# A change to a kernel

A Trainium2 kernel in raw Bass. Each change is traced through the code before it is run; then its result is given, and at the end why.

## The inputs

From the reference program:

~~~python
kernel_name = 'mk_flamingo_gated_d1_seqx_r4_e9f7d0'
~~~

The reference program's inputs, by name, type and shape:

~~~text
x: float32 [4, 512, 256]
ctx_1024: float32 [4, 512, 256]
mask_Bx1xSxS2_ik1: int32 [4, 1, 512, 512]
g_xattn: float32 [1]
g_ffn: float32 [1]
L0_xattn_adj: float32 [512, 512]
L0_xattn_Wq: float32 [256, 256]
L0_xattn_bq: float32 [256]
L0_xattn_Wk: float32 [256, 256]
L0_xattn_bk: float32 [256]
L0_xattn_Wv: float32 [256, 256]
L0_xattn_bv: float32 [256]
L0_xattn_Wo: float32 [256, 256]
L0_xattn_bo: float32 [256]
L0_ffn_gate_w: float32 [8, 256]
L0_ffn_w1: float32 [8, 256, 1024]
L0_ffn_b1: float32 [8, 1024]
L0_ffn_w2: float32 [8, 1024, 256]
L0_ffn_b2: float32 [8, 256]
~~~

## The kernel

This version passes the check below. Parts that the changes do not touch are left out, as marked.

~~~python
from contextlib import ExitStack
import concourse.bass as bass
from concourse import mybir
ALU = mybir.AluOpType
ACT = mybir.ActivationFunctionType
AX = mybir.AxisListType
F32 = mybir.dt.float32
BF16 = mybir.dt.bfloat16
I32 = mybir.dt.int32
ds = bass.ds
P = 128
EPS = 1e-5
# ... lines 13 to 15 left out
PAIRS = sum(K_PARTS)
def build(nc, x, ctx_in, mask, g_xattn, g_ffn, adj, Wq, bq, Wk, bk, Wv, bv, Wo, bo,
          gate_w, w1, b1, w2, b2, out):
    B, S, E = x.shape
    X, _, DFF = w1.shape
    D = P // PAIRS
    H = E // D
    QT = S // P
    EC = E // P
    FC = DFF // P
# ... lines 26 to 30 left out
    EARLY = -(-(KNOWN - X * (P - 1)) // P)
# ... lines 32 to 43 left out
    TILES = GROUPS * TPG
    HALF = S // QH
    VW = 32
    EX = E + X
    HALF_ORDER = (0, 2, 1, 3)
    NQ = P // (HG * D)
    assert (D, H, E, S, NQ) == (16, 16, 256, 512, 2)
    NB = 6
    NS = 3
    NTB = 2
# ... lines 54 to 67 left out
    def before(n, bufs):
        t = n % TILES
        if t >= bufs:
            return n - bufs
        if n < TILES:
# ... lines 73 to 79 stand in the diff
    TAIL_A = [(15, "heads", 0), (18, "heads", 1), (23, "turn", 0), (25, "turn", 1), (29, "out", 0),
              (33, "out", 1), (51, "rank", 0)]
    USES = sorted([(10, "values", 0), (11, "values", 1)] + TAIL_A
                  + [(12, "gate x", 0), (13, "next x", 0), (14, "next x", 1), (17, "next ctx", 0), (19, "next ctx", 1),
                     (20, "next q", 0), (26, "next k", 0), (30, "next q", 1), (35, "next k", 1)]
                  + [(45, "heads", 2), (46, "heads", 3), (50, "turn", 2), (52, "turn", 3), (53, "out", 2),
                     (56, "out", 3)], key=lambda use: use[0])
    LAST_USES = sorted([(10, "values", 0), (11, "values", 1), (12, "gate x", 0), (13, "heads", 0), (14, "heads", 1), (16, "turn", 0),
# ... lines 88 to 93 left out
    NEXT_USES = [(k, w, a) for k, w, a in USES if w.startswith("next")]
# ... lines 95 to 100 left out
    CAST_STEPS = {n + VE_QK_AT + 1: (i, w, a) for i, (n, w, a) in enumerate(USES)
                  if w in ("next q", "next k")}
    SPLIT_STEPS = {n + 1: use for n, use in CAST_STEPS.items()}
    SLOT_STEPS, SCATTERED_STEP = ((54, 59, 62, 67), (41, 43, 46, 47)), (73, 60)
    TABLE_STEPS = (41, 42, 43, 44, 45, 48, 49, 50, 51, 52, 65, 66)
    INDEX_STEP, NORMED_STEPS = TILES - 5, (TILES - 5, TILES - 2)
    ABS_STEPS = {29: 0, 34: 1, 40: 2, 45: 3}
# ... lines 108 to 114 stand in the diff
    assert PER % 2 == 0 and len(NEXT_USES) == NEXT
    def at_step(uses, n):
        return [(i, w, a) for i, (k, w, a) in enumerate(uses) if k == n]
    def ready(b, i):
        return b * PER + (PRE + i + 1)
    def free(b, i):
        return b * (PER // 2) + (PRE + i) // 2
    def first_next(j):
        return FIRST_NEXT + j - PRE
    def setup_at(what):
        return PRO.index(what) - PRE
    with ExitStack() as st:
        def sb(name, shape, dt=F32):
            return st.enter_context(nc.sbuf_tensor(name, shape, dt))
        def sem(name):
            return st.enter_context(nc.semaphore(name))
# ... lines 131 to 139 left out
        vals = sb("vals", [P, QT, H, VW])
# ... lines 141 to 152 left out
        woT = sb("woT", [P, EC, EX])
        minus_half = sb("minus_half", [P, QT])
        ident = sb("ident", [P, P])
# ... lines 156 to 161 left out
        rowsp = early[0:2 * EC, 4 * E + P:5 * E].rearrange("c (g d h) -> c g d h", g=NQ, d=D)
        colsm = sb("colsm", [P, X * FC + 4])
        gateT = sb("gateT", [P, EC, VW])
        gm = sb("gm", [P, 2])
        xgs = sb("xgs", [P, P])
        xg = sb("xg", [P, QT, X])
# ... lines 168 to 173 stand in the diff
        b1c = colsm[:, 0:X * FC]
        bqc = colsm[:, X * FC:X * FC + EC]
        bkc = colsm[:, X * FC + EC:X * FC + 2 * EC]
        rows = sb("rows", [P, 2, EX + E])
# ... lines 178 to 183 stand in the diff
        hT = adjm[:].rearrange("p t s -> p (t s)").rearrange("p (u c t) -> p u c t", u=2, c=FC)
        xgT = xT[:].rearrange("p k (u t) -> p u k t", u=4)[:, 0:2]
        orow = cT[:, 0].rearrange("p (u e) -> p u e", u=2)
# ... lines 187 to 226 left out
        bank = [st.enter_context(nc.psum_tensor(f"bank{i}", [P, 512], F32)) for i in range(8)]
        sc_bank, tr_bank, pv_bank, sp_bank = bank[0:NS], bank[NS:NS + NTB], bank[5], bank[6:8]
# ... lines 229 to 238 left out
        (s_small, s_gatew, s_bcast, s_x, s_ctx, s_mask, s_const, s_m, s_stat, s_mv, s_rstd,
         s_xn, s_p0, s_rest, s_p1, s_parts, s_stack, s_adjm, s_penal, s_v, s_score,
         s_xT, s_masked, s_shact, s_shpool, s_trans, s_cact, s_abs, s_pv, s_osb, s_tg, s_vinit) = [
            sem(n) for n in (
                "small", "gatew", "bcast", "x", "ctx", "mask", "const", "m", "stat", "mv",
                "rstd", "xn", "p0", "rest", "p1", "parts", "stack", "adjm", "penal", "v",
                "score", "xT", "masked", "shact", "shpool", "trans", "cact", "abs", "pv", "osb", "tg", "vinit")]
        s_wraw = [sem(f"wraw{w}") for w in range(4)]
        s_waited = [sem("waited0"), sem("waited1")]
# ... lines 248 to 253 stand in the diff
        s_eps, t_eps, s_half = sem("eps"), sem("t_eps"), sem("half")
        s_md = [sem("md0"), sem("md1")]
        (t_rinv, t_attn, t_atT, t_x1, t_stat, t_mv, t_rstd, t_row, t_rowfree, r_dve, t_ones) = [
            sem("t_" + n) for n in (
                "rinv", "attn", "atT", "x1", "stat", "mv", "rstd", "row", "rowfree", "r_dve", "ones")]
        (r_exp, r_sub, r_oh, r_pair, r_scat, r_free, r_ids, r_init, r_eid, r_w2,
         r_b2, r_mx, r_st, r_wt) = [sem("r_" + n) for n in (
             "exp", "sub", "oh", "pair", "scat", "free", "ids", "init", "eid",
             "w2", "b2", "mx", "st", "wt")]
        r_slots = [sem("r_slots0"), sem("r_slots1")]
        (f_xt, f_xgT, f_h, f_hT, f_y, f_tmp, f_out, f_gi) = [
            sem("f_" + n) for n in ("xt", "xgT", "h", "hT", "y", "tmp", "out", "gi")]
        e_dve, e_eid, e_slots, e_idx = (sem("e_" + n) for n in ("dve", "eid", "slots", "idx"))
        e_w1 = [sem(f"e_w1{u}") for u in range(len(ew1))]
        e_row, e_x1 = ([sem(f"e_{n}{u}") for u in range(EROWS)] for n in ("row", "x1"))
        e_sc = [sem(f"e_sc{u}") for u in range(EOUT)]
        f_w1 = [sem("f_w1_0"), sem("f_w1_1")]
        f_row = [sem("f_row0"), sem("f_row1")]
        f_x1 = [sem("f_x1_0"), sem("f_x1_1")]
        f_sc = [sem("f_sc0"), sem("f_sc1")]
# ... lines 274 to 282 left out
        def wait_apart(eng, s, value):
            eng.wait_ge(s, value)
            eng.sem_inc(s_waited[eng is nc.vector], 1)
# ... lines 286 to 306 left out
        def _(sp):
# ... lines 308 to 323 left out
            for dst, src in ((bvb[:], bv), (bob[:, 0:E], bo)):
                sp.dma_start(dst, src.rearrange("(o e) -> o e", o=1).to_broadcast([P, E])).then_inc(s_bcast, 16)
            for n, g in enumerate((g_xattn, g_ffn)):
                sp.dma_start(gr[:, n:n + 1], g.rearrange("(o e) -> o e", o=1).to_broadcast([P, 1])).then_inc(s_bcast, 16)
# ... lines 328 to 455 left out
        def _(po):
            po.memset(ident[:], 0.0).then_inc(s_const, 1)
# ... lines 458 to 464 left out
            po.memset(vals[:], 0.0).then_inc(s_vinit, 1)
            def norm(b):
                wait_apart(po, s_mv, b * QT + QT)
                po.tensor_scalar(mv[:, :, 1], mv[:, :, 1], EPS, None, ALU.add).then_inc(s_eps, 1)
# ... lines 469 to 474 left out
            po.wait_ge(s_vinit, 1)
            po.memset(vals[:, :, :, D:D + 1], 1.0).then_inc(s_vinit, 1)
# ... lines 477 to 495 left out
            po.memset(live[:, 1:], 1.0).then_inc(s_const, 1)
            po.memset(dead[:, 0:1], 1e6).then_inc(s_const, 1)
# ... lines 498 to 503 stand in the diff
            for d in (x1_d, xn_d):
                po.dma_start(d[TOK:TOK + 1, :], zrow).then_inc(r_fill, 16)
            def mask(b, qt):
                wait_apart(po, s_penal, b * QT + qt + 1)
                po.tensor_tensor(adjm[:, qt], adjr[:, qt], maski[:, qt].bitcast(F32), ALU.subtract
                                 ).then_inc(s_adjm, 1)
            def cast(b, i, t, m):
                wait_apart(po, s_md[i % 2], free(b, i) + 1)
                po.tensor_copy(parts[:, t, 1, m], rest[:]).then_inc(s_p1, 1)
            def split(t, m, nxt):
                po.wait_ge(s_p1, nxt * 4 + (2 * m + t + 1))
                po.tensor_tensor(parts[:, t, 2, m], rest[:], parts[:, t, 1, m], ALU.subtract).then_inc(s_parts, 1)
# ... lines 516 to 519 left out
            def tail_rstd(b, k):
                u = k % 2
                wait_apart(po, t_mv, b * 4 + k + 1)
                po.tensor_scalar(mv2[:, u, 1:2], mv2[:, u, 1:2], EPS, None, ALU.add).then_inc(t_eps, 1)
# ... lines 524 to 529 left out
                if b < B:
                    if k == 0:
                        wait_apart(po, t_xg, b + 1)
                    po.tensor_copy(xres[:, u, E:], xg[:, k]).then_inc(t_xe, 1)
# ... lines 534 to 543 left out
            def slots_written(b):
                po.wait_ge(r_scat, b * (16 * QT) + 16 * QT)
                po.sem_inc(r_free, 1)
# ... lines 547 to 677 left out
        def _(pe):
            def bank_free(b, i):
                k = PRE + i
                if b > 0 or k >= 2:
                    pe.wait_ge(s_md[k % 2], free(b, i))
                return sp_bank[k % 2]
            pe.wait_ge(s_const, 3)
            def turn_w(w, i):
                pe.wait_ge(s_wraw[w], 16)
                o = bank_free(0, i)
                for k in range(EC):
                    for m in range(EC):
                        mm = pe.transpose(o[:, k * E + m * P:k * E + (m + 1) * P],
# ... lines 691 to 704 left out
            pe.transpose(o[:, nr:nr + nq], rowsp.rearrange("c g d h -> c (g d h)"), ident[0:nq, 0:nq]).then_inc(s_m, 1)
            def turn_in(b, i, src, k):
                o = bank_free(b, i)
                for t in range(QT):
                    mm = pe.transpose(o[:, t * P:(t + 1) * P], src[:, t, k * P:(k + 1) * P], ident[:])
                mm.then_inc(s_m, 1)
            def project(b, i, w, src, m, k):
                o = bank_free(b, i) if k == 0 else sp_bank[i % 2]
                mm = pe.matmul(o[:], wT[:, w, k, m * P:(m + 1) * P], src[:, k],
                               start=k == 0, stop=k == EC - 1)
                if k == EC - 1:
                    mm.then_inc(s_m, 1)
# ... lines 717 to 738 left out
            def values(b, i, h):
                o = bank_free(b, i)
                for t in range(2):
                    for k in range(EC):
                        mm = pe.matmul(o[:, t * E:(t + 1) * E], cT[:, k, (2 * h + t) * P:(2 * h + t + 1) * P],
                                       wT[:, 2, k], start=k == 0, stop=k == EC - 1)
                mm.then_inc(s_m, 1)
            def tail_use(b, i, what, k):
                if what == "rank":
# ... lines 748 to 755 left out
                    for t in range(t0, t1 - 1):
                        for t2 in range(t + 1, t1):
                            mm = pe.matmul(o[:, t2 * X:(t2 + 1) * X], ones[:], onehot[:, t], start=False,
                                           stop=t == t1 - 2)
                    mm.then_inc(s_m, 1)
                    return
                if what == "gate x":
                    o = bank_free(b, i)
                    for c in range(EC):
                        for t in range(QT):
                            mm = pe.matmul(o[VW * t:VW * (t + 1), 0:P], gateT[:, c], xT[:, c, t * P:(t + 1) * P],
                                           start=c == 0, stop=c == EC - 1)
                    mm.then_inc(s_m, 1)
                    return
                u = k % 2
                if what == "heads":
                    o = bank_free(b, i)
                    for a in range(NG):
                        mm = pe.transpose(o[:, a * P:(a + 1) * P], o_sb[:, a, int(k < 2), u * P:(u + 1) * P],
                                          ident[:])
                if what == "turn":
                    pe.wait_ge(t_attn, b * 4 + k + 1)
                    o = bank_free(b, i)
                    for c in range(EC):
                        mm = pe.transpose(o[:, c * P:(c + 1) * P], attn[:, u, c * P:(c + 1) * P], ident[:])
                if what == "out":
                    pe.wait_ge(t_atT, b * 4 + k + 1)
                    o = bank_free(b, i)
# ... lines 784 to 791 stand in the diff
                m = n % TILES % NS
                if before(n, NS) is not None:
# ... lines 794 to 797 left out
            def transposes(b, n):
# ... lines 799 to 805 left out
                for c in range(QT):
                    mm = pe.transpose(tr_bank[n % NTB][:, c * P:(c + 1) * P], prob[:, n % TILES % NB, c * P:(c + 1) * P],
                                      ident[:])
                mm.then_inc(s_trans, 1)
            def weigh(b, g, c):
# ... lines 811 to 814 left out
                for j in range(HG):
                    mm = pe.matmul(pv_bank[32 * j:32 * j + 32, (g % 2) * HALF:(g % 2 + 1) * HALF],
                                   vals[:, c, hg * HG + j, :], pt[:, g % 2, c, j, :],
                                   start=c == 0, stop=c == QT - 1)
                if c == QT - 1:
                    mm.then_inc(s_pv, 1)
            def step(b, n, uses, last=False):
# ... lines 822 to 829 left out
                if n >= LP + TPG and (n - LP) % TPG in (0, 2):
                    g, c = divmod(n - LP - TPG, TPG)
                    if g == 0 and c == 0:
                        pe.wait_ge(s_v, b * 2 + 2)
# ... lines 834 to 838 left out
                for i, what, k in at_step(uses, n):
                    if what == "heads" and k == 2:
                        pe.wait_ge(s_osb, b * GROUPS + (NG + 2))
                    if what == "values":
                        values(b, i, k)
                    elif what.startswith("next"):
# ... lines 845 to 856 left out
            for n in range(LAG):
                step(0, n, USES)
                if n < LT:
# ... lines 860 to 867 stand in the diff
                    for k in range(EC):
                        mm = pe.transpose(o[:, k * VW:(k + 1) * VW], gate_r[:, k * P:(k + 1) * P], ident[0:VW, 0:VW])
                    mm.then_inc(s_m, 1)
                if n == FOLD_STEP:
                    gate = setup_at("gate")
                    pe.wait_ge(s_md[gate % 2], free(0, gate) + 1)
# ... lines 874 to 878 left out
                    pe.matmul(pv_bank[:, EC * X:(EC + 1) * X], xgs[0:VW], ident[0:VW, 0:X], start=True, stop=True
                              ).then_inc(s_wog, 1)
# ... lines 881 to 883 left out
            def early_turn(s):
                pe.wait_ge(e_row[s % EROWS], 16 * (s // EROWS + 1))
                for k in range(EC):
                    mm = pe.transpose(xg_bank(s % 2)[:, k * P:(k + 1) * P],
                                      erow[s % EROWS][1][:, k * P:(k + 1) * P], ident[:])
                mm.then_inc(f_xt, 1)
            def early_hidden(s, half):
# ... lines 891 to 895 left out
                for c in range(half * FC // 2, (half + 1) * FC // 2):
                    for k in range(EC):
                        mm = pe.matmul(h_bank(u, c), ew1[w][:, k, c * P:(c + 1) * P], xgT[:, u, k],
                                       start=k == 0, stop=k == EC - 1)
                    mm.then_inc(f_h, 1)
# ... lines 901 to 904 left out
            def early_y(s, half):
                u = s % 2
                e = pe.value_load(eid[0:1, s:s + 1], min_val=0, max_val=X - 1)
                if half == 0:
                    pe.wait_ge(f_tmp, (1, 3, 3, 3, 4)[s])
                    if s in (2, 3):
                        pe.wait_ge(s_md[s % 2], tail_free(("out", 1) if s == 2 else ("rank", 1)))
                    pe.wait_ge(r_w2, 16 * X)
                for c in range(half * FC // 2, (half + 1) * FC // 2):
                    pe.wait_ge(f_hT, s * FC + c + 1)
                    w = w2s[:, ds(e, 1), c, :].rearrange("p x e -> p (x e)")
                    mm = pe.matmul(early_y_bank(s), hT[:, u, c], w, start=c == 0, stop=c == FC - 1)
                if half == 1:
                    mm.then_inc(f_y, 1)
            def last_tail(what, k):
                tail_use(B, LAST_TAIL.index((what, k)) + LAST_SHIFT, what, k)
# ... lines 921 to 948 left out
            def turn_rows(i, v):
                pe.wait_ge(f_row[v], i * 16 + 16)
                for k in range(EC):
                    mm = pe.transpose(xg_bank((v + EARLY) % 2)[:, k * P:(k + 1) * P], rows[:, v, EX + k * P:EX + (k + 1) * P],
# ... lines 953 to 964 left out
            def expert(j, i, v, last=False):
# ... lines 966 to 969 left out
                for c in range(FC):
                    for k in range(EC):
                        mm = pe.matmul(h_bank(u, c), w1s[:, v, k, c * P:(c + 1) * P], xgT[:, u, k],
                                       start=k == 0, stop=k == EC - 1)
                    mm.then_inc(f_h, 1)
# ... lines 975 to 977 left out
                for c in range(FC):
                    pe.wait_ge(f_hT, j * FC + (EARLY * FC + c + 1))
                    mm = pe.matmul(y_bank(u), hT[:, u, c],
                                   w2s[:, ds(e, 1), c, :].rearrange("p x e -> p (x e)"),
                                   start=c == 0, stop=c == FC - 1)
                mm.then_inc(f_y, 1)
# ... lines 984 to 991 left out
        def _(act):
            def turned_w(w, i):
                act.wait_ge(s_m, ready(0, i))
                act.activation(wT[:, w] if w < 3 else woT[:, :, 0:E],
                               sp_bank[i % 2][:].rearrange("p (k f) -> p k f", k=EC), ACT.Copy,
                               ).then_inc(s_md[i % 2], 1)
            def turned_heads(w, i):
                act.wait_ge(s_m, ready(0, i))
                act.activation(wT[:, w].rearrange("p k (g d h) -> p (k g) h d", g=E // (HG * D), d=D),
                               sp_bank[i % 2][:].rearrange("p (g h d) -> p g h d", h=HG, d=D), ACT.Copy,
                               scale=float(D) ** -0.5 if w == 0 else 1.0).then_inc(s_md[i % 2], 1)
            turned_heads(0, setup_at("Wq"))
            act.wait_ge(s_small, 48)
            act.activation(rowsp.rearrange("c g d h -> c g h d"), rowsq.rearrange("c (g h d) -> c g h d", h=HG, d=D),
                           ACT.Copy).then_inc(s_perm, 1)
            turned_heads(1, setup_at("Wk"))
            small = setup_at("small")
            act.wait_ge(s_m, ready(0, small))
            act.activation(colsm[:], sp_bank[small % 2][:, 0:X * FC + 2 * EC], ACT.Copy).then_inc(s_tg, 1)
            act.wait_ge(s_tg, 1)
            act.activation(bqc, bqc, ACT.Copy, scale=float(D) ** -0.5).then_inc(s_md[small % 2], 1)
            act.wait_ge(s_md[small % 2], free(0, small) + 1)
            def next_use(b, i, what, k, nxt):
                o = sp_bank[i % 2]
                act.wait_ge(s_m, ready(b, i))
                if what in ("next x", "next ctx"):
                    dst = xT if what == "next x" else cT
                    act.activation(dst[:, k], o[:], ACT.Copy).then_inc(s_xT, 1)
                    act.wait_ge(s_xT, nxt * 4 + (1 if what == "next x" else 3) + k)
                    act.sem_inc(s_md[i % 2], 1)
                else:
                    t = int(what == "next k")
# ... lines 1024 to 1028 left out
                    act.activation(parts[:, t, 0, k], o[:], ACT.Identity,
                                   bias=(bqc, bkc)[t][:, k:k + 1]).then_inc(s_p0, 1)
            def tail_use(b, i, what, k):
                if what == "gate x":
                    act.wait_ge(s_m, ready(b, i))
                    act.activation(xgs[:], sp_bank[i % 2][:, 0:P], ACT.Copy).then_inc(s_xgs, 1)
                    act.wait_ge(s_xgs, b + 1)
                    act.sem_inc(s_md[i % 2], 1)
                if what == "turn":
                    act.wait_ge(s_m, ready(b, i))
                    act.activation(atT[:, k % 2], sp_bank[i % 2][:, 0:E].rearrange("p (k q) -> p k q", k=EC),
# ... lines 1040 to 1045 stand in the diff
            def take_abs(b, qt):
                if qt == 0:
                    act.wait_ge(s_mask, b * 16 + 16)
                act.activation(maski[:, qt].bitcast(F32), maski[:, qt], ACT.Abs).then_inc(s_abs, 1)
            def shut_out(b, qt):
                act.wait_ge(s_abs, b * QT + qt + 1)
                act.activation(maski[:, qt].bitcast(F32), maski[:, qt].bitcast(F32), ACT.Relu, scale=-SHUT,
                               bias=shut[:]).then_inc(s_penal, 1)
            def step(b, n, uses, last=False):
# ... lines 1055 to 1063 left out
                if n >= LO + TPG and (n - LO) % TPG == 0:
                    g = (n - LO) // TPG - 1
                    act.wait_ge(s_pv, b * GROUPS + g + 1)
                    act.activation(o_sb[:, heads_of(g), g // NG], pv_bank[:, (g % 2) * HALF:(g % 2 + 1) * HALF],
                                   ACT.Copy).then_inc(s_osb, 1)
                if n in ABS_STEPS and not last:
                    take_abs(b + 1, ABS_STEPS[n])
                if n in SHUT_STEPS and not last:
                    shut_out(b + 1, SHUT_STEPS[n])
# ... lines 1073 to 1078 stand in the diff
                    if what in ("next q", "next k"):
                        next_use(b, i, what, k, b + 1)
                if n == EXP_STEP[last]:
                    route_exp(b)
                k = n - 1
                if k >= 0 and (k < TILES or not last) and shift_on_act(k, last):
                    m = k % TILES % NB
                    act.wait_ge(s_masked, b * TILES + k + 1)
                    act.activation(prob[:, m], prob[:, m], ACT.Identity, scale=-1.0,
                                   bias=negmax[:, m:m + 1]).then_inc(s_shact, 1)
            act.wait_ge(s_half, 2)
            for j, (n, what, k) in enumerate(NEXT_USES):
                next_use(0, first_next(j), what, k, 0)
                if (what, k) == ("next ctx", 1):
                    take_abs(0, 0)
                    shut_out(0, 0)
                if (what, k) == ("next k", 0):
                    take_abs(0, 1)
                    shut_out(0, 1)
                if (what, k) == ("next q", 1):
# ... lines 1099 to 1101 left out
            for n in range(LAG):
                step(0, n, USES)
                if n in FIRST_ABS_STEPS:
                    take_abs(0, FIRST_ABS_STEPS[n])
                if n in FIRST_SHUT_STEPS:
# ... lines 1107 to 1112 stand in the diff
                    gate = setup_at("gate")
                    act.wait_ge(s_m, ready(0, gate))
                    act.activation(gateT[:].rearrange("p k x -> p (k x)"), sp_bank[gate % 2][:, 0:EC * VW],
                                   ACT.Copy).then_inc(s_md[gate % 2], 1)
                    act.wait_ge(s_bcast, 64)
                    act.activation(tg[:], gr[:], ACT.Tanh).then_inc(s_tg, 1)
                if n == FOLD_STEP:
                    act.wait_ge(s_wog, 1)
                    act.activation(woT[:, :, E:], pv_bank[:, 0:EC * X].rearrange("p (c x) -> p c x", c=EC), ACT.Copy
                                   ).then_inc(s_wog, 1)
                    act.activation(bob[:, E:], pv_bank[:, EC * X:(EC + 1) * X], ACT.Copy).then_inc(s_wog, 1)
# ... lines 1124 to 1126 left out
            def turned_rows(s, u):
                act.wait_ge(f_xt, s + 1)
                act.activation(xgT[:, u], xg_bank(u).rearrange("p (k q) -> p k q", k=EC),
                               ACT.Copy).then_inc(f_xgT, 1)
            def hidden(s, u, e, half):
                act.wait_ge(f_h, s * FC + (half + 1) * (FC // 2))
                for c in range(half * FC // 2, (half + 1) * FC // 2):
                    act.activation(hT[:, u, c], h_bank(u, c), ACT.Relu, bias=b1c[:, ds(e * FC + c, 1)]
# ... lines 1135 to 1137 left out
            def last_tail(what, k):
                tail_use(B, LAST_TAIL.index((what, k)) + LAST_SHIFT, what, k)
# ... lines 1140 to 1142 left out
            act.activation(o_sb[:, heads_of(GROUPS - 1), (GROUPS - 1) // NG],
                           pv_bank[:, (GROUPS - 1) % 2 * HALF:((GROUPS - 1) % 2 + 1) * HALF], ACT.Copy).then_inc(s_osb, 1)
# ... lines 1145 to 1183 left out
        def _(ve):
# ... lines 1185 to 1191 left out
            def norm(b, t):
                ve.wait_ge(s_rstd, b + 1)
                ve.tensor_scalar(xin[:, t], xin[:, t], mv[:, t, 0:1], rstd[:, t:t + 1],
                                 ALU.subtract, ALU.mult).then_inc(s_xn, 1)
            def next_use(b, i, what, m, nxt):
                if what not in ("next q", "next k"):
                    return
                t = int(what == "next k")
                k = 2 * m + t + 1
                ve.wait_ge(s_p0, nxt * 4 + k)
                if nxt > 0 or k > 1:
                    ve.wait_ge(s_parts, nxt * 4 + (k - 1))
# ... lines 1204 to 1219 stand in the diff
                    u = k % 2
                    o4 = o[:].rearrange("p (h w) -> p h w", w=VW)
                    ve.wait_ge(s_m, ready(b, i))
                    ve.reciprocal(rinv[:, u], o4[:, :, D]).then_inc(t_rinv, 1)
                    ve.wait_ge(t_rinv, b * 4 + k + 1)
                    ve.tensor_tensor(attn[:, u].rearrange("p (h d) -> p h d", d=D), o4[:, :, 0:D],
                                     rinv[:, u].rearrange("p (h o) -> p h o", o=1).to_broadcast([P, H, D]),
                                     ALU.mult).then_inc(t_attn, 1)
                    ve.wait_ge(t_attn, b * 4 + k + 1)
                    ve.sem_inc(s_md[i % 2], 1)
                if what == "out":
                    u = k % 2
                    r = rows[:, u]
                    ve.wait_ge(s_m, ready(b, i))
# ... lines 1234 to 1237 left out
                    if k == 0 and b < B:
                        if b > 0:
                            ve.wait_ge(t_xe, b * 4)
# ... lines 1241 to 1251 stand in the diff
                    if b < B:
                        place_tokens(b, i, o, b)
                    else:
                        if k == 1:
                            first = LAST_TAIL.index(("rank", 0)) + LAST_SHIFT
# ... lines 1257 to 1265 stand in the diff
            def norm_row(b, k):
                u = k % 2
                r = rows[:, u]
                ve.wait_ge(t_rstd, b * 4 + k + 1)
                ve.tensor_scalar(r[:, EX:], r[:, 0:E], mv2[:, u, 0:1], rstd2[:, u:u + 1],
                                 ALU.subtract, ALU.mult).then_inc(t_row, 1)
# ... lines 1272 to 1278 left out
            def link(ins, call):
                Links.k += 1
                ins.then_inc(r_dve, 1)
                ve.wait_ge(r_dve, call * ROUTE_LINKS + Links.k)
            def route_shift(call, logits, t0=0, t1=QT):
# ... lines 1284 to 1286 left out
                ve.tensor_tensor(logit[:, t0:t1], logit[:, t0:t1], per_tile(mx[:, t0:t1], t1 - t0), ALU.subtract
# ... lines 1288 to 1306 left out
            def place_tokens(b, i, o, call, t0=0, t1=QT):
                ve.tensor_tensor(place[:, t0:t1], o[:, t0 * X:t1 * X].rearrange("p (t x) -> p t x", x=X),
                                 per_expert(region[:], t1 - t0), ALU.add).then_inc(r_mx, 1)
                ve.wait_ge(r_mx, call + 1)
                ve.tensor_tensor(region[:], region[:], o[:, QT * X:(QT + 1) * X], ALU.add).then_inc(s_md[i % 2], 1)
            def place_rest(b, call, t0=0, t1=QT):
# ... lines 1313 to 1316 left out
                ve.tensor_scalar(posi[:, t0:t1], posf[:, t0:t1], dead[:, ds(b, 1)], None, ALU.add).then_inc(r_pair, 1)
            class Early:
                k = 0
            def early(ins):
                Early.k += 1
                ins.then_inc(e_dve, 1)
# ... lines 1323 to 1352 left out
            def early_done():
                early(ve.tensor_tensor(done[:, 1:], least[:, 1:], least[:, 0:X - 1], ALU.subtract))
                early(ve.tensor_tensor(stepd[:, 0:X - 1], done[:, 1:], done[:, 0:X - 1], ALU.subtract))
# ... lines 1356 to 1358 left out
            def early_span():
                early(ve.tensor_scalar(stepd[:], stepd[:], float(P), float(TOK), ALU.mult, ALU.add))
            def step(b, n, uses, last=False):
                if n < TILES or not last:
# ... lines 1363 to 1368 left out
                    wait_apart(ve, s_score, b * TILES + n + 1)
                    ve.tensor_tensor_reduce(out=prob[:, m % NB], in0=sc_bank[m % NS][:], in1=adjm[:, qt],
# ... lines 1371 to 1385 stand in the diff
                    route_shift(b, b * 4 + 2)
                if n == PICK_STEPS[last][0]:
# ... lines 1388 to 1433 left out
            def centre():
                ve.wait_ge(s_gatew, 16)
                ve.tensor_reduce(gm[0:VW, 0:1], gate_r, AX.X, ALU.add).then_inc(s_gc, 1)
                ve.wait_ge(s_gc, 1)
# ... lines 1438 to 1450 stand in the diff
                norm(0, t)
            small = setup_at("small")
            ve.wait_ge(s_md[small % 2], free(0, small) + 1)
            for j, (n, what, m) in enumerate(NEXT_USES):
                i = first_next(j)
                next_use(0, i, what, m, 0)
                if what in ("next q", "next k"):
                    t = int(what == "next k")
                    ve.wait_ge(s_md[i % 2], free(0, i) + 1)
                    ve.tensor_copy(parts[:, t, 1, m], rest[:]).then_inc(s_p1, 1)
                    ve.wait_ge(s_p1, 2 * m + t + 1)
                    ve.tensor_tensor(parts[:, t, 2, m], rest[:], parts[:, t, 1, m], ALU.subtract
                                     ).then_inc(s_parts, 1)
                if (what, m) == ("next q", 1):
                    for t in range(QT):
                        norm_stats(1, t)
            for n in range(LAG):
                step(0, n, USES)
                if n in FIRST_NORM_STEPS:
# ... lines 1470 to 1475 stand in the diff
            ve.wait_ge(s_vinit, 2)
            ve.wait_ge(s_const, 19)
            ve.wait_ge(t_ones, 3)
            ve.wait_ge(r_fill, 32)
            ve.sem_inc(t_rowfree, 2)
            ve.sem_inc(r_free, 1)
            ve.sem_inc(s_osb, 2)
# ... lines 1483 to 1488 stand in the diff
            def expert_out(s, e, y, x, o, w):
                ve.tensor_tensor(o, y, b2b[:, ds(e, 1), :].rearrange("p x e -> p (x e)"), ALU.add).then_inc(f_tmp, 1)
                ve.wait_ge(f_tmp, s + 3)
                ve.scalar_tensor_tensor(out=o, in0=o, scalar=w, in1=x, op0=ALU.mult, op1=ALU.add).then_inc(f_out, 1)
# ... lines 1493 to 1500 left out
            def last_tail(what, k):
                tail_use(B, LAST_TAIL.index((what, k)) + LAST_SHIFT, what, k)
                return LAST_TAIL.index((what, k)) + LAST_SHIFT
            ve.wait_ge(r_b2, 16)
            last_tail("heads", 0)
# ... lines 1506 to 1513 stand in the diff
            route_tops(B + 1, *RANKED[1])
            route_first(B, B + 1, *RANKED[1])
            route_weight(B + 1, *RANKED[1])
            early_out(0)
            last_rank = last_tail("rank", 1)
            early_out(1)
            linked = (B + 2) * ROUTE_LINKS
            def then(ins):
                nonlocal linked
                linked += 1
                ins.then_inc(r_dve, 1)
                ve.wait_ge(r_dve, linked)
            ve.wait_ge(s_md[last_rank % 2], free(B, last_rank) + 1)
            then(ve.tensor_tensor(cnt[:], region[:], region0[:], ALU.subtract))
            then(ve.tensor_tensor(cmp_t[:], cnt[:].rearrange("p (x o) -> p x o", o=1).to_broadcast([P, X, NT]),
                                  thr[:].rearrange("p (o t) -> p o t", o=1).to_broadcast([P, X, NT]), ALU.is_gt))
            then(ve.tensor_reduce(tiles[:], cmp_t[:], AX.X, ALU.add))
            then(ve.tensor_tensor(tiles[:], tiles[:], done[:], ALU.subtract))
            then(ve.scalar_tensor_tensor(out=span[:], in0=tiles[:], scalar=-float(P), in1=stepd[:], op0=ALU.mult, op1=ALU.add))
# ... lines 1533 to 1548 left out
            ve.tensor_scalar(base_i[:, EARLY:], bf_l, least[:, 0:1], float(X * TOK), ALU.add, ALU.min).then_inc(r_eid, 1)
            for s in range(2, EARLY):
                early_out(s)
            def expert(j):
# ... lines 1553 to 1556 left out
                ve.scalar_tensor_tensor(out=rows[:, v, 0:E], in0=b2b[:, ds(e, 1), :].rearrange("p x e -> p (x e)"),
                                        scalar=w, in1=rows[:, v, 0:E], op0=ALU.mult, op1=ALU.add).then_inc(f_tmp, 1)
# ... lines 1559 to 1562 left out
                ve.scalar_tensor_tensor(out=orow[:, v], in0=y_bank(s % 2), scalar=w, in1=rows[:, v, 0:E],
                                        op0=ALU.mult, op1=ALU.add).then_inc(f_out, 1)
# ... lines 1565 to 1587 left out
~~~

## The check

Each version is built for the chip and then run in the instruction-level simulator with its race detector on. The run must end, and the outputs must be finite and agree with the reference within bounds. A version can fail by a data race, a semaphore race, a deadlock, NaN or inf, wrong values, a read of memory that it has not written, or a refusal by the build. The simulator fills memory that was never written with NaN and refuses most reads of bytes that still belong to an earlier tile. The race detector takes semaphore waits and drains, with what follows from them, as order. Queue order serves between TensorE's matmuls and transposes, except in the row-tile case below; on another engine it does not order a compute instruction's write after an earlier compute instruction's read, whatever the distance. It also counts as data races, when nothing orders them, two engines on one PSUM bank and 32-partition quadrant, reads included; two matmuls from different row tiles of one tiling mode into one bank and quadrant; and two Pool instructions in which different Q7 cores both read or both write the same 16 partitions, the cores being counted from each operand's start partition. A wait on an engine's compute instruction covers its earlier compute instructions. Most reads of SBUF or PSUM bytes last written under another tensor's name are refused, padding included.

## Change 1, to the kernel above

~~~diff
--- before.py
+++ after.py
@@ -73,7 +73,7 @@
             return None
         return n - t - 1 - (TILES - 1 - t) % bufs
     PRO = ["Wq", "Wk", "small", "next x", "next x", "next ctx", "next ctx", "next q", "next k", "next q", "next k",
-           "Wv", "Wo", "gate"]
+           "Wv", "bv", "Wo", "bias", "gate"]
     PRE = len(PRO)
     FIRST_NEXT = PRO.index("next x")
     NEXT = 8
@@ -108,7 +108,8 @@
     SHUT_STEPS = {31: 0, 36: 1, 44: 2, 48: 3}
     FIRST_ABS_STEPS, FIRST_SHUT_STEPS = {1: 2, 4: 3}, {2: 2, 5: 3}
     MASK_STEPS, LATE_MASK_STEPS = {42: 0, 44: 1}, {13: 2, 15: 3}
-    WV_STEP, WO_STEP, CENTRE_STEP, GATE_STEP, FOLD_STEP, FIRST_NORM_STEPS = 3, 6, 7, 8, 9, (2, 3, 4, 5)
+    WV_STEP, BV_STEP, WO_STEP, CENTRE_STEP, BIAS_STEP, GATE_STEP, FOLD_STEP, FIRST_NORM_STEPS = 3, 3, 3, 6, 7, 8, 9, (1, 3, 7, 5)
+    SPLIT_BIAS = 12
     assert min(USES)[0] >= LAG and max(USES)[0] + 3 < LAG + TILES
     PER = len(USES)
     LAST_SHIFT = len(LAST_USES) - PER
@@ -168,6 +169,8 @@
         std = sb("std", [P, B, QT])
         bvb = sb("bvb", [P, E])
         bob = sb("bob", [P, EX])
+        bias3 = sb("bias3", [P, EX], BF16)
+        pick = sb("pick", [P, P], BF16)
         gr = sb("gr", [P, 2])
         tg = sb("tg", [P, 2])
         logit = sb("logit", [P, QT, X])
@@ -178,6 +181,7 @@
         xres = sb("xres", [P, 2, EX])
         attn = sb("attn", [P, 2, E])
         atT = sb("atT", [P, 2, EC, P])
+        bvT = atT[:, 1]
         zrow = atT[0:1, 0].rearrange("p c q -> p (c q)")
         gate_r, gate_b = attn[0:VW, 0], attn[0:VW, 1]
         b2b = maski[:].rearrange("p t s -> p (t s)").bitcast(F32).rearrange("p (x e) -> p x e", x=X)
@@ -248,6 +252,7 @@
         t_x, t_out = ([sem(f"{n}{k}") for k in range(2)] for n in ("t_xres", "t_out"))
         s_gz, s_gc, s_wog, s_std, s_xgs = (sem(n) for n in ("gz", "gc", "wog", "std", "xgs"))
         t_xg, t_xe, t_logit = sem("t_xg"), sem("t_xe"), sem("t_logit")
+        s_bias, s_pick = sem("bias"), sem("pick")
         s_adj, s_perm, s_issued = sem("adj"), sem("perm"), sem("issued")
         s_first = [sem(f"first{g}") for g in range(NG)]
         r_fill, r_filled = sem("r_fill"), sem("r_filled")
@@ -498,6 +503,11 @@
             po.memset(dead[:, 1:], 0.0).then_inc(s_const, 1)
             po.memset(o_sb[:, :, 1, :], 1.0).then_inc(t_ones, 1)
             po.memset(logit[:], 0.0).then_inc(t_ones, 1)
+            po.memset(pick[:], 0.0).then_inc(s_pick, 1)
+            po.wait_ge(s_pick, 1)
+            for r in range(3):
+                po.memset(pick[32 * r:32 * r + 1], 1.0).then_inc(s_pick, 1)
+            po.wait_ge(s_pick, 4)
             po.memset(xres[:, :, E:], 0.0).then_inc(t_ones, 1)
             po.memset(zrow, 0.0).then_inc(r_init, 1)
             po.wait_ge(r_init, 1)
@@ -784,8 +794,12 @@
                     if k == 0 and b < B:
                         pe.wait_ge(s_xgs, b + 1)
                         pe.transpose(o[:, EX:EX + P], xgs[:], ident[:])
+                    if b == 0 and k == 0:
+                        pe.wait_ge(s_bias, 7)
+                        pe.wait_ge(s_pick, 4)
+                    pe.matmul(o[:, 0:EX], pick[:], bias3[:], start=True, stop=False)
                     for c in range(EC):
-                        mm = pe.matmul(o[:, 0:EX], atT[:, u, c], woT[:, c], start=c == 0, stop=c == EC - 1)
+                        mm = pe.matmul(o[:, 0:EX], atT[:, u, c], woT[:, c], start=False, stop=c == EC - 1)
                 mm.then_inc(s_m, 1)
             def scores(b, par, n):
                 g, qt, q2, h, j = tile_of(n)
@@ -860,8 +874,21 @@
                     keep_busy(5, pv_bank)
                 if n == WV_STEP:
                     turn_w(2, setup_at("Wv"))
+                if n == BV_STEP:
+                    pe.wait_ge(s_bcast, 64)
+                    o = bank_free(0, setup_at("bv"))
+                    for c in range(EC):
+                        mm = pe.transpose(o[:, c * P:(c + 1) * P], bvb[:, c * P:(c + 1) * P], ident[:])
+                    mm.then_inc(s_m, 1)
                 if n == WO_STEP:
                     turn_w(3, setup_at("Wo"))
+                if n == BIAS_STEP:
+                    for w in ("bv", "Wo"):
+                        pe.wait_ge(s_md[setup_at(w) % 2], free(0, setup_at(w)) + 1)
+                    o = bank_free(0, setup_at("bias"))
+                    for c in range(EC):
+                        mm = pe.matmul(o[:, 0:E], bvT[:, c], woT[:, c, 0:E], start=c == 0, stop=c == EC - 1)
+                    mm.then_inc(s_m, 1)
                 if n == GATE_STEP:
                     pe.wait_ge(s_gc, 3)
                     o = bank_free(0, setup_at("gate"))
@@ -1040,6 +1067,14 @@
                                    ACT.Copy).then_inc(t_atT, 1)
                     act.wait_ge(t_atT, b * 4 + k + 1)
                     act.sem_inc(s_md[i % 2], 1)
+            def values(b, i, h):
+                act.wait_ge(s_m, ready(b, i))
+                if b == 0 and h == 0:
+                    act.wait_ge(s_vinit, 2)
+                act.activation(vals[:, 2 * h:2 * h + 2, :, 0:D], sp_bank[i % 2][:].rearrange("p (t h d) -> p t h d", t=2, d=D),
+                               ACT.Copy).then_inc(s_v, 1)
+                act.wait_ge(s_v, b * 2 + h + 1)
+                act.sem_inc(s_md[i % 2], 1)
             def route_exp(call, t0=0, t1=QT):
                 act.wait_ge(r_sub, call + 1)
                 act.activation(logit[:, t0:t1], logit[:, t0:t1], ACT.Exp).then_inc(r_exp, 1)
@@ -1073,6 +1108,8 @@
                 for i, what, k in at_step(uses, n - ACT_AT):
                     if what in ("next x", "next ctx"):
                         next_use(b, i, what, k, b + 1)
+                    elif what == "values":
+                        values(b, i, k)
                     elif not what.startswith("next"):
                         tail_use(b, i, what, k)
                 for i, what, k in at_step(uses, n - ACT_QK_AT):
@@ -1107,6 +1144,11 @@
                     shut_out(0, FIRST_SHUT_STEPS[n])
                 if n == WV_STEP:
                     turned_w(2, setup_at("Wv"))
+                if n == BV_STEP:
+                    bv_use = setup_at("bv")
+                    act.wait_ge(s_m, ready(0, bv_use))
+                    act.activation(bvT.rearrange("p c q -> p (c q)"), sp_bank[bv_use % 2][:, 0:EC * P], ACT.Copy
+                                   ).then_inc(s_md[bv_use % 2], 1)
                 if n == WO_STEP:
                     turned_w(3, setup_at("Wo"))
                 if n == GATE_STEP:
@@ -1204,16 +1246,6 @@
                 ve.scalar_tensor_tensor(out=rest[:], in0=sp_bank[i % 2][:], scalar=(bqc, bkc)[t][:, m:m + 1],
                                         in1=parts[:, t, 0, m], op0=ALU.add, op1=ALU.subtract
                                         ).then_inc(s_md[i % 2], 1)
-            def values(b, i, h):
-                ve.wait_ge(s_m, ready(b, i))
-                for t in range(2):
-                    ins = ve.tensor_tensor(vals[:, 2 * h + t, :, 0:D],
-                                           sp_bank[i % 2][:, t * E:(t + 1) * E].rearrange("p (h d) -> p h d", d=D),
-                                           bvb[:].rearrange("p (h d) -> p h d", d=D), ALU.add)
-                    ins.then_inc((s_rest, s_v)[t], 1)
-                ve.wait_ge(s_v, b * 2 + h + 1)
-                ve.wait_ge(s_rest, b * 2 + h + 1)
-                ve.sem_inc(s_md[i % 2], 1)
             def tail_use(b, i, what, k):
                 o = sp_bank[i % 2]
                 if what == "heads":
@@ -1241,11 +1273,9 @@
                         ve.tensor_tensor(xg[:], o[:, EX:EX + P].rearrange("p (t x) -> p t x", t=QT)[:, :, 0:X],
                                          per_tile(std[:, b], QT), ALU.mult).then_inc(t_xg, 1)
                         ve.wait_ge(t_xg, b + 1)
-                    ve.tensor_tensor(r[:, 0:EX], o[:, 0:EX], bob[:], ALU.add).then_inc(s_md[i % 2], 1)
-                    ve.wait_ge(s_md[i % 2], free(b, i) + 1)
                     if b * 4 + k >= 2:
                         ve.wait_ge(t_xe, b * 4 + k - 1)
-                    ve.scalar_tensor_tensor(out=r[:, 0:EX], in0=r[:, 0:EX], scalar=tg[:, 0:1], in1=xres[:, u],
+                    ve.scalar_tensor_tensor(out=r[:, 0:EX], in0=o[:, 0:EX], scalar=tg[:, 0:1], in1=xres[:, u],
                                             op0=ALU.mult, op1=ALU.add).then_inc(t_x1, 1)
                 if what == "rank":
                     ve.wait_ge(s_m, ready(b, i))
@@ -1257,9 +1287,10 @@
                             ve.wait_ge(s_md[first % 2], free(B, first) + 1)
                         place_tokens(b, i, o, b + k, *RANKED[k])
                         place_rest(b, b + k, *RANKED[k])
-            def row_stats(b, k):
+            def row_stats(b, i, k):
                 u = k % 2
                 ve.wait_ge(t_x1, b * 4 + k + 1)
+                ve.sem_inc(s_md[i % 2], 1)
                 ve.bn_stats(st2[:, u], rows[:, u, 0:E]).then_inc(t_stat, 1)
                 wait_apart(ve, t_stat, b * 4 + k + 1)
                 ve.bn_aggr(mv2[:, u], st2[:, u]).then_inc(t_mv, 1)
@@ -1371,15 +1402,13 @@
                                             scale=-1.0, scalar=BIG, op0=ALU.add, op1=ALU.min,
                                             accum_out=negmax[:, m % NB:m % NB + 1]).then_inc(s_masked, 1)
                 for i, what, k in at_step(uses, n - VE_AT):
-                    if what == "values":
-                        values(b, i, k)
-                    elif not what.startswith("next"):
+                    if what != "values" and not what.startswith("next"):
                         tail_use(b, i, what, k)
                 for i, what, k in at_step(uses, n - VE_QK_AT):
                     next_use(b, i, what, k, b + 1)
                 for i, what, k in at_step(uses, n - OUT_STATS_AT):
                     if what == "out":
-                        row_stats(b, k)
+                        row_stats(b, i, k)
                 if n in ROW_STEPS[last]:
                     norm_row(b, ROW_STEPS[last][n])
                 if n == SHIFT_STEP[last]:
@@ -1438,13 +1467,31 @@
                 ve.tensor_scalar(gm[0:VW, 0:1], gm[0:VW, 0:1], -1.0 / E, None, ALU.mult).then_inc(s_gc, 1)
                 ve.wait_ge(s_gc, 2)
                 ve.tensor_scalar(gate_r, gate_r, gm[0:VW, 0:1], None, ALU.add).then_inc(s_gc, 1)
+            def join_bias(i):
+                ve.wait_ge(s_m, ready(0, i))
+                ve.wait_ge(s_bcast, 64)
+                ve.tensor_tensor(bob[:, 0:E], bob[:, 0:E], sp_bank[i % 2][:, 0:E], ALU.add).then_inc(s_bias, 1)
+                ve.wait_ge(s_bias, 1)
+                ve.sem_inc(s_md[i % 2], 1)
+            def gate_bias():
                 ve.wait_ge(s_gc, 3)
-                ve.wait_ge(s_bcast, 64)
                 ve.tensor_tensor(gate_b, gate_r, bob[0:VW, 0:E], ALU.mult).then_inc(s_gc, 1)
                 ve.wait_ge(s_gc, 4)
                 ve.tensor_reduce(gm[0:VW, 1:2], gate_b, AX.X, ALU.add).then_inc(s_gc, 1)
                 ve.wait_ge(s_gc, 5)
                 ve.tensor_copy(xgs[0:VW], gm[0:VW, 1:2].to_broadcast([VW, P])).then_inc(s_gc, 1)
+            def split_bias():
+                ve.wait_ge(s_wog, 3)
+                ve.tensor_copy(bias3[:], bob[:]).then_inc(s_bias, 1)
+                ve.wait_ge(s_bias, 2)
+                ve.tensor_tensor(bob[:], bob[:], bias3[:], ALU.subtract).then_inc(s_bias, 1)
+                ve.wait_ge(s_bias, 3)
+                ve.tensor_copy(bias3[32:64], bob[32:64]).then_inc(s_bias, 1)
+                ve.tensor_copy(bias3[64:P], bob[64:P]).then_inc(s_bias, 1)
+                ve.wait_ge(s_bias, 5)
+                ve.tensor_tensor(bob[64:P], bob[64:P], bias3[64:P], ALU.subtract).then_inc(s_bias, 1)
+                ve.wait_ge(s_bias, 6)
+                ve.tensor_copy(bias3[64:P], bob[64:P]).then_inc(s_bias, 1)
             for t in range(QT):
                 norm_stats(0, t)
             for t in range(QT):
@@ -1470,6 +1517,9 @@
                     norm(1, FIRST_NORM_STEPS.index(n))
                 if n == CENTRE_STEP:
                     centre()
+                if n == BIAS_STEP:
+                    join_bias(setup_at("bias"))
+                    gate_bias()
             ve.wait_ge(s_tg, 2)
             ve.wait_ge(s_wog, 3)
             ve.wait_ge(s_bcast, 64)
@@ -1483,6 +1533,8 @@
             for b in range(B - 1):
                 for n in range(LAG, LAG + TILES):
                     step(b, n, USES)
+                    if b == 0 and n == SPLIT_BIAS:
+                        split_bias()
             for n in range(LAG, LO + TILES + 1):
                 step(B - 1, n, LAST_USES, True)
             ve.sem_inc(f_tmp, 2)
@@ -1506,8 +1558,7 @@
             last_tail("heads", 1)
             last_tail("rank", 0)
             for k in range(2):
-                last_tail("out", k)
-                row_stats(B, k)
+                row_stats(B, last_tail("out", k), k)
             for k in range(2):
                 norm_row(B, k)
             route_shift(B + 1, B * 4 + 2, *RANKED[1])
~~~

### Trace

**1. The hunks in order.**
- `PRO` gains "bv" and "bias": `PRE` goes 14 → 16. Indices become Wv 11, bv 12, Wo 13, bias 14, gate 15.
- Step constants: two new names, `SPLIT_BIAS = 12`, and `FIRST_NORM_STEPS` becomes (1, 3, 7, 5).
- New SBUF tensors `bias3` and `pick` (bf16), alias `bvT = atT[:, 1]`, semaphores `s_bias` and `s_pick`.
- Pool: memsets of `pick`.
- PE "out": a `pick`·`bias3` matmul opens the group. PE setup: `bvb` transposes, then the bias matmul.
- ACT: takes over `values`, without the `bvb` add, and copies into `bvT`.
- VE: loses `values` and the `bob` add. The "out" bank release moves to `row_stats`. `join_bias`, `gate_bias` and `split_bias` are added.

**2. The tuple.** There are eight names and the values 3, 3, 3, 6, 7, 8, 9, (1, 3, 7, 5). So WV = BV = WO = 3, CENTRE = 6, BIAS = 7, GATE = 8, FOLD = 9. At n = 3 both PE and ACT take Wv, bv, Wo in `PRO` order, so `s_m` reaches 12, 13, 14, which matches `ready(0, i)` = index + 1. Bias gives 15 and gate 16.

**3. Bank counts in setup.** For b = 0, `free` = index // 2.
- Bank 0 (even indices): bv (12) waits `s_md[0]` ≥ 6, from indices 0 to 10, and ACT's copy makes 7. Bias (14) waits 7, and `join_bias` makes 8. USES 0 (index 16) waits 8.
- Bank 1: Wv waits 5 and makes 6. Wo waits 6 and makes 7. Gate waits 7 and makes 8.
- The bias step waits `s_md[0]` ≥ 7 (`bvT` written) and `s_md[1]` ≥ 7 (`woT` written).
- `setup_at` is negative, but `PRE` is even, so `i % 2` equals `k % 2`.

The counts agree on both banks.

**4. `pick`.** The three memsets start at partitions 0, 32 and 64, one partition each. They follow `po.wait_ge(s_pick, 1)` on the zero fill. Do different Q7 cores write the same 16 partitions without order? The three targets lie in separate 16-partition blocks, and the zero fill is waited for. `s_pick` ends at 4, which is what PE waits for.

**5. `split_bias` and the arithmetic.** `s_bias` runs 1 (join), 2, 3, 4 and 5, 6, 7. Each read follows a wait on its writer, and both inputs of the last subtract start at partition 64. Row 0 of `bias3` holds the high part, row 32 the middle part and row 64 the low part. All 128 rows are written, so the zero rows of `pick` multiply finite values. The first read of `bob[:, E:]` sits behind `s_wog` ≥ 3. The softmax weights sum to 1, so moving bv into bv·Woᵀ + bo is an identity. `gate_bias` reads `bob` after `s_bias` ≥ 1. The later overwrite of `bob` follows the completed wait `s_gc` ≥ 4.

**6. Can `split_bias` be late?** VE runs it after step 12. PE first needs `s_bias` ≥ 7 at ("out", 0), step 29. `LAG` is left out. The assert gives LAG ≤ 10 and FOLD_STEP = 9 needs LAG ≥ 10, so n = 12 lies inside the main loop. No cycle forms.

**7. The "out" group.** The `pick` matmul has `start=True` over 128 partitions and writes columns 0:EX. The transpose before it writes EX:EX+P, and its data survives because only bits are cleared. The following matmuls accumulate. The bf16 operands and the fp32 PSUM output are legal. VE's scalar_tensor_tensor has one PSUM tensor input. The release waits on `t_x1` in `row_stats`, one increment per use as before. `OUT_STATS_AT` is left out, so the delay of that release cannot be counted.

**8. The removed wait in VE "out".** `ve.wait_ge(s_md[i % 2], free(b, i) + 1)` ordered the `bob` add before the next instruction. That add is gone. The write to `r[:, 0:EX]` now comes after the `t_xe` wait rather than before it, so it has more order, not less.

**9. ACT `values`.** The first write to `vals` waits `s_vinit` ≥ 2, the wait VE previously supplied. `s_v` counts 2 per batch and PE waits `b * 2 + 2`. Is the overwrite of `vals` ordered after the previous batch's `weigh` reads? It follows `s_m` from a later PE instruction, and a wait covers PE's earlier instructions. The access pattern is 4-D, (t, h, d), with the same element mapping as the two old instructions.

**10. `bvT` aliasing.** `atT[:, 1]` is read by the bias matmul and next written by ACT at ("turn", 1), after a later `s_m`. `zrow` is `atT[0:1, 0]`, a disjoint range.

**11. `FIRST_NORM_STEPS`.** The loop calls `norm(1, FIRST_NORM_STEPS.index(n))`.
- Old order: n = 2, 3, 4, 5 gave t = 0, 1, 2, 3.
- New order: n = 1 → t0, n = 3 → t1, n = 5 → t3, n = 7 → t2.
- `s_xn` goes 5, 6, 7, 8, now with tile 3 before tile 2.

Does a reader wait for a partial count? `turn_in` transposes all four tiles in one use ("next x" at step 13), so the full count 8 suffices there, and all four tiles are done by n = 7. The `s_xn` waits are left out.

**12. The earlier first norm.** `norm(1, 0)` now runs at n = 1 and writes `xin[:, 0]` in place. It waits `s_rstd` ≥ 2. Batch 1 statistics were already taken from `xin` in the prologue (`norm_stats(1, t)` after "next q" 1), so batch 1 data is there and batch 0's readers came before it. Could Pool delay `s_rstd` behind work that needs VE step 1 or later? The position of Pool's `norm(1)` is left out.

**13. PE at n = 3.** PE now waits for a bank three times in one step. Wv needs index 9 freed, bv needs index 10 freed, and Wo needs ACT's Wv copy at ACT's n = 3. That copy needs only `s_m` ≥ 12 and ACT's steps 0 to 3. At n = 7, VE waits `s_m` ≥ 15, which PE gives after `s_md` values from ACT's n = 3. PE at n = 8 waits `s_gc` ≥ 3 from VE's n = 6. Fold needs `xgs` from `gate_bias` at VE's n = 7, and `s_gc` still ends at 6. The chain always points backwards in step number.

**14. PSUM collisions.** In `join_bias`, VE reads bank 0 only after `s_m` ≥ 15 and releases it after `s_bias` ≥ 1. No other engine holds the bank in that window.

**15. Weighing.** The printed lines show no certain fault. The riskiest new access is PE's read of `bias3` and `pick`, which `pe.wait_ge(s_bias, 7)` and `pe.wait_ge(s_pick, 4)` close. The remaining doubts, in rank order:
- SBUF growth of about 0.8 KiB per partition against a total that cannot be formed.
- The unseen `s_xn` waits under the swapped tile order.
- The delayed "out" release.

The forecast is a pass.

Verdict before the run: it passes the check (chance of passing: 62 in 100).

### Result

The version passed the check.

## Why change 1 passed

A near version failed with a data race:

~~~text
RaceCondition: Serialization hazard (Pool instruction with Q7 core 0 writing SBUF partitions 32-47 then Pool instruction with Q7 core 2 writing SBUF partitions 32-47): the earlier instruction is Pool instruction #37 and engine Pool is only synchronized with Pool instructions through #35 when the current instruction issues; two Q7 cores both reading, or both writing, the same 16 SBUF partitions at the same time can corrupt data and hang the Pool engine (seen on trn2 hardware). Make the Pool engine wait for the earlier instruction's completion before it issues the current one.
Earlier instruction:
[cut]
~~~

From that version to this one:

~~~diff
--- before.py
+++ after.py
@@ -508,4 +508,5 @@
             for r in range(3):
                 po.memset(pick[32 * r:32 * r + 1], 1.0).then_inc(s_pick, 1)
+            po.wait_ge(s_pick, 4)
             po.memset(xres[:, :, E:], 0.0).then_inc(t_ones, 1)
             po.memset(zrow, 0.0).then_inc(r_init, 1)
~~~

The weakest place was the Pool queue around the `pick` fills. The rule comes from the check and the message: two Pool instructions in which different Q7 cores write the same 16 partitions race when nothing orders them, with cores counted from each operand's start partition.

Each `po.memset(pick[32 * r:32 * r + 1], 1.0)` therefore runs on core 0, on partition 0, 32 or 64. The next instruction, `po.memset(xres[:, :, E:], 0.0)`, starts at partition 0, so core 2 writes partitions 32-47 and core 4 writes 64-79. The tensors differ, but the partition blocks are the same.

`po.wait_ge(s_pick, 4)` closes this: the zero fill gives 1 and the three fills give 2 to 4, so all are complete before the `xres` memset issues. The near version lacks only that line. Its message reports core 0 and then core 2 writing partitions 32-47. Synchronisation through #35 with #37 as the earlier instruction fits the zero fill as #35 and the r = 1 fill as #37; the later one is cut from the message, but the `xres` memset is the first printed Pool instruction after the r = 1 fill in which core 2 writes partitions 32-47 (the r = 2 fill is core 0 on partition 64).

The Trainium skill, in "GPSIMD Engine Reference", says consecutive Pool instructions are no barrier between Q7 cores. The message adds that the clash can corrupt data and hang Pool on trn2. The simulator pass settles nothing about the chip.

The trace in hindsight. The forecast was right, but its reasons missed the line that mattered most. Step 4 tested the fills against each other and against the zero fill, not against the following `xres` memset, and never cited `po.wait_ge(s_pick, 4)`. Step 15 named PE's read of `bias3` and `pick` as the riskiest access instead.

One sentence is false as written. Step 13 ends by saying that the chain always points backwards in step number, but PE's Wo use at n = 3 waits on ACT's Wv copy at n = 3, and VE's `join_bias` at n = 7 waits on PE's bias matmul at n = 7. These waits stay within one step, where they follow `PRO` order and form no cycle.

Steps 6, 7, 11 and 12 rested on left-out lines (`LAG`, `OUT_STATS_AT`, the `s_xn` waits, Pool's `norm(1)`). The pass settles, for the simulator, the SBUF growth (784 bytes per partition if `X` is 8: 528 for `bias3`, 256 for `pick`), the swapped norm order and the delayed "out" release.

To carry over. When a change adds a Pool instruction whose operand starts at a partition other than 0, count its Q7 cores from that start and compare them with the Pool instructions before and after it, even on other tensors. A different core writing the same 16 partitions needs a completion wait or an explicit drain on Pool itself.
